# A change to a kernel

A Trainium2 kernel in Tile. Each change is traced through the code before it is run; then its result is given, and at the end why.

## The inputs

From the reference program:

~~~python
kernel_name = 'mk_gnn_preln_d4_gnn_r8_9f9e7b'
~~~

The reference program's inputs, by name, type and shape:

~~~text
x: float32 [512, 512]
src: int32 [16384]
dst: int32 [16384]
L0_gnn_Wq: float32 [512, 512]
L0_gnn_bq: float32 [512]
L0_gnn_Wk: float32 [512, 512]
L0_gnn_bk: float32 [512]
L0_gnn_Wv: float32 [512, 512]
L0_gnn_bv: float32 [512]
L0_gnn_Wo: float32 [512, 512]
L0_gnn_bo: float32 [512]
L0_gnn_W1: float32 [512, 1024]
L0_gnn_b1: float32 [1024]
L0_gnn_W2: float32 [1024, 512]
L0_gnn_b2: float32 [512]
L0_gnn_g1: float32 [512]
L0_gnn_be1: float32 [512]
L0_gnn_g2: float32 [512]
L0_gnn_be2: float32 [512]
L1_gnn_wc: float32 [512, 512]
L1_gnn_wn: float32 [512, 512]
L1_gnn_bias: float32 [512]
L2_gnn_gate_W: float32 [512, 4]
L2_gnn_gate_b: float32 [4]
L2_gnn_Wl: float32 [4, 2, 512, 512]
L2_gnn_bl: float32 [4, 2, 512]
L2_gnn_Wr: float32 [4, 2, 512, 512]
L3_gnn_W: float32 [512, 512]
L3_gnn_b: float32 [512]
~~~

## The kernel

This version passes the check below. Parts that the changes do not touch are left out, as marked.

~~~python
from contextlib import ExitStack
import concourse.bass as bass
import concourse.tile as tile
from concourse import mybir
from concourse.masks import make_identity
from concourse._compat import with_exitstack
F32 = mybir.dt.float32
F16 = mybir.dt.float16
BF16 = mybir.dt.bfloat16
R = mybir.dt.float32r
I32 = mybir.dt.int32
AF = mybir.ActivationFunctionType
ALU = mybir.AluOpType
AX = mybir.AxisListType
PSUM = bass.MemoryType.PSUM
P = 128
N = 512
D = 512
E = 16384
NB = N // P
KB = D // P
H = 8
HD = D // H
FF = 2 * D
FB = FF // P
NX = 4
NCH = E // P
# ... lines 28 to 33 stand in the diff
    x, src, dst, Wq, bq, Wk, bk, Wv, bv, Wo, bo, W1, b1, W2, b2, g1, be1, g2, be2,
    wc, wn, bias1, gate_W, gate_b, Wl, bl, Wr, W3, b3, out,
):
    nc = tc.nc
    const = ctx.enter_context(tc.tile_pool(name="const", bufs=1))
    wpool = ctx.enter_context(tc.tile_pool(name="wpool", bufs=5))
    bcp = ctx.enter_context(tc.tile_pool(name="bcp", bufs=6))
    small = ctx.enter_context(tc.tile_pool(name="small", bufs=4))
    rows = ctx.enter_context(tc.tile_pool(name="rows", bufs=2))
    ps_mm = tc.alloc_tile_pool(name="ps_mm", bufs=2, space=PSUM)
    ps_lo = tc.alloc_tile_pool(name="ps_lo", bufs=2, space=PSUM)
    ps_sc = tc.alloc_tile_pool(name="ps_sc", bufs=1, space=PSUM)
    banks = [(ps_mm, "mm"), (ps_mm, "mm"), (ps_lo, "lo")]
    taken = [0]
    def bank(name):
        pool, tag = banks[taken[0] % len(banks)]
        taken[0] += 1
        return pool.tile([P, 512], F32, tag=tag, name=name)
    nc.scalar.preload_act_table_set("natural_log_exp_and_others")
    sd_i = const.tile([P, 2, NCH], I32, name="sd_i")
    xs = const.tile([P, NB, D], F32, name="xs")
# ... lines 55 to 59 left out
    BQ, BK, B1, BL, G1, BE1 = 0, 4, 8, 16, 32, 36
    def load_vecs():
        at = 0
# ... lines 63 to 72 left out
        t = bcp.tile([P, 512], F32, tag="bc", name=name)
# ... lines 74 to 76 left out
    wq = load_w(Wq, "wq", nc.scalar)
# ... lines 78 to 88 left out
    g1_b, be1_b = load_bc(g1, "g1_b"), load_bc(be1, "be1_b")
    w1 = [load_w(W1[:, i * 512:(i + 1) * 512], f"w1_{i}") for i in range(2)]
    w2 = [load_w(W2[i * 512:(i + 1) * 512, :], f"w2_{i}") for i in range(2)]
    b2_b, g2_b, be2_b = load_bc(b2, "b2_b"), load_bc(g2, "g2_b"), load_bc(be2, "be2_b")
    ones = const.tile([P, 1], F32, name="ones")
    nc.vector.memset(ones, 1.0)
    iota_h = const.tile([P, M], F16, name="iota_h")
    iota8 = const.tile([P, P, 8], F16, name="iota8")
    with tc.tile_pool(name="iotap", bufs=1) as iotap:
        iota8_i = iotap.tile([P, P, 8], I32, name="iota8_i")
        nc.gpsimd.iota(iota8_i, pattern=[[1, P], [0, 8]], base=0, channel_multiplier=0)
        nc.vector.tensor_copy(iota8, iota8_i)
        iota_i = iotap.tile([P, M], I32, name="iota_i")
        nc.gpsimd.iota(iota_i, pattern=[[1, M]], base=0, channel_multiplier=0)
# ... lines 103 to 105 left out
    minus_r = const.tile([P, P], R, name="minus_r")
    nc.vector.tensor_scalar(minus_r, ident, -1.0, None, op0=ALU.mult)
    ones_f = const.tile([P, P], F32, name="ones_f")
    nc.vector.memset(ones_f, 1.0)
    ones_r = const.tile([P, P], R, name="ones_r")
    nc.vector.tensor_copy(ones_r, ones_f)
    tri_i = const.tile([P, NX, NX], I32, name="tri_i")
    nc.gpsimd.iota(tri_i, pattern=[[1, NX], [-1, NX]], base=0, channel_multiplier=0)
    tri = const.tile([P, NX, NX], F32, name="tri")
    nc.vector.tensor_scalar(tri, tri_i, 0.0, None, op0=ALU.is_gt)
    h = const.tile([P, NB, D], F32, name="h")
    hT = const.tile([P, KB, N], F32, name="hT")
# ... lines 118 to 123 left out
    def rsqrt_end(ve, r0, n, name):
# ... lines 125 to 127 left out
        nc.vector.tensor_scalar(t, t, -0.5, 1.5, op0=ALU.mult, op1=ALU.add)
        rs = small.tile([P, n], F32, tag=f"rs{n}", name=f"rs_{name}")
        nc.vector.tensor_mul(rs, t, r0)
        return rs
    def stats_begin(some, name):
        n = len(some)
        mv = small.tile([P, n, 2], F32, tag=f"mv{n}", name=f"mv_{name}")
        for i, row in enumerate(some):
            st = small.tile([P, 6], F32, tag="st", name=f"st_{name}_{i}")
            nc.vector.bn_stats(st, row)
            nc.vector.bn_aggr(mv[:, i, :], st)
        ve = small.tile([P, n], F32, tag=f"ve{n}", name=f"ve_{name}")
        nc.vector.tensor_scalar(ve, mv[:, :, 1], EPS, None, op0=ALU.add)
        return mv, rsqrt_begin(ve, n, name)
    def stats_end(begun):
        return begun[0], rsqrt_end(*begun[1])
    def stats(some, name):
        return stats_end(stats_begin(some, name))
    def norm_relu_begin(blocks, name):
        mv, begun = stats_begin([xs[:, b, :] for b in blocks], f"{name}{blocks[0]}")
        ts = []
        for i, b in enumerate(blocks):
            t = rows.tile([P, D], F32, tag="r0", name=f"nr_{name}{b}")
            nc.vector.tensor_scalar(t, xs[:, b, :], mv[:, i, 0:1], 0.0, op0=ALU.subtract, op1=ALU.max)
            ts.append(t)
        return ts, begun
    def norm_relu_end(blocks, name, begun, first=None):
        rs = rsqrt_end(*begun[1])
        for i, b in enumerate(blocks):
            nc.scalar.activation(h[:, b, :], begun[0][i], AF.Copy, scale=rs[:, i:i + 1])
            if first is not None:
                nc.scalar.activation(first, begun[0][i], AF.Copy, scale=rs[:, i:i + 1])
    def norm_relu(blocks, name, first=None):
        norm_relu_end(blocks, name, norm_relu_begin(blocks, name), first)
    def turn(dst_t, src_t, b, name):
        p = bank(f"tp_{name}{b}")
        for k in range(KB):
            nc.tensor.transpose(p[:, k * P:(k + 1) * P], src_t[:, b, k * P:(k + 1) * P], ident)
        nc.scalar.copy(dst_t[:, :, b * P:(b + 1) * P], p.rearrange("p (k n) -> p k n", k=KB))
    def mm(p, pairs):
        for i, (a, c) in enumerate(pairs):
            nc.tensor.matmul(p, a, c, start=(i == 0), stop=(i == len(pairs) - 1))
    def blk(t, k, j):
        return t[:, k, j * P:(j + 1) * P]
    vecs = const.tile([P, 40], F32, name="vecs")
    ffp = tc.alloc_tile_pool(name="ffp", bufs=1)
    att = tc.alloc_tile_pool(name="att", bufs=1)
# ... lines 175 to 182 stand in the diff
    C = deg_p.tile([P, NB, N], R, name="C")
    ideg_b = deg_p.tile([P, N], F32, name="ideg_b")
    cnt = deg_p.tile([P, NB], F32, name="cnt")
    ct_p = tc.alloc_tile_pool(name="ct_p", bufs=1, side="right")
    CT = ct_p.tile([P, NB, N], R, name="CT")
    W = N // 2
    LEFT, RIGHT = slice(0, W), slice(W, N)
    def first_norm(blocks, begun):
        mv, rs = stats_end(begun)
        nb = small.tile([P, 2], F32, tag="nb", name=f"nb{blocks[0]}")
        nc.vector.scalar_tensor_tensor(nb, mv[:, :, 0], -1.0, rs, op0=ALU.mult, op1=ALU.mult)
        for i, b in enumerate(blocks):
            nc.scalar.activation(h[:, b, :], xs[:, b, :], AF.Relu, bias=nb[:, i:i + 1], scale=rs[:, i:i + 1])
    def project_mm(w, off, j, cols):
        p = bank(f"pqk{off}_{j}_{cols.start}")[:, :W]
        mm(p, [(blk(w, k, j), hT[:, k, cols]) for k in range(KB)])
        return p
    def project_out(p, t, off, j, cols):
        nc.scalar.activation(t[:, j, cols], p, AF.Identity, bias=vecs[:, off + j:off + j + 1])
    def project(w, t, off, j, cols):
        project_out(project_mm(w, off, j, cols), t, off, j, cols)
    AHEAD = 12
    cps = ps_lo.tile([P, M], F32, tag="lo", name="cps")
# ... lines 206 to 208 left out
    def row_act(c):
        if c < NCH and c % 16 in (5, 10, 15):
            dist = ohp.tile([P, M], F16, tag="dist", bufs=2, name=f"dist{c}")
            nc.scalar.activation(dist, iota_h, AF.Abs, bias=nsrc[:, c:c + 1])
            by_act[c] = ohp.tile([P, M], BF16, tag="oha", bufs=5, name=f"oha{c}")
            nc.scalar.activation(by_act[c], dist, AF.Relu, bias=dw_f[:, c:c + 1], scale=ndw[:, c:c + 1])
    def count(c):
        if c % 8 == 0:
            ohd[0] = ohp.tile([P, P, 8], F16, tag="ohd", bufs=3, name=f"ohd{c}")
            nc.vector.tensor_tensor(ohd[0], iota8, dlow_h[:, None, c:c + 8].to_broadcast([P, P, 8]), op=ALU.is_equal)
        if c in by_act:
            ohs = by_act.pop(c)
        else:
            ohs = ohp.tile([P, M], BF16, tag="ohs", name=f"ohs{c}")
            nc.vector.tensor_scalar(ohs, iota_h, src_f[:, c:c + 1], dw_f[:, c:c + 1],
                                    op0=ALU.is_equal, op1=ALU.mult)
        nc.tensor.matmul(cps, ohd[0][:, :, c % 8], ohs, start=(c == 0), stop=(c == NCH - 1))
    def turn_vecs():
        pv = bank("pv")
        nc.tensor.transpose(pv[:, :40], vec_r, ident[:40, :40])
        nc.scalar.copy(vecs, pv[:, :40])
# ... lines 230 to 236 stand in the diff
        for j in range(KB):
            for g in range(2):
                o = g * HD
# ... lines 240 to 255 stand in the diff
        for g in (slice(0, 4), slice(4, 8)):
# ... lines 257 to 285 stand in the diff
        if b == 0:
            aps[hf] = [ps_lo.tile([P, 2, W], F32, tag="lo", name=f"aps{hf}_{k}") for k in range(2)]
        for j in range(KB):
# ... lines 289 to 302 stand in the diff
            nc.tensor.matmul(p, blk(hT, k, b), wv[:, k, :], start=(k == 0), stop=(k == KB - 1))
# ... lines 304 to 313 stand in the diff
        for k in range(2):
            nc.scalar.copy(qT[:, 2 * k:2 * k + 2, hf * W:(hf + 1) * W], aps[hf][k])
    def wo_mm(b, p, ks):
        for k in ks:
            nc.tensor.matmul(p, blk(qT, k, b), wo[:, k, :], start=(k == 0), stop=(k == KB - 1))
    def residual(p, b, name):
        y = rows.tile([P, D], F32, tag="r0", name=f"{name}{b}")
        nc.vector.tensor_add(y, p, h[:, b, :])
        return y
    def count_turn(b):
        p = bank(f"pc{b}")
        for j in range(NB):
            nc.tensor.transpose(p[:, j * P:(j + 1) * P], blk(CT, j, b).bitcast(F32), ident)
        return lambda: nc.scalar.activation(C[:, b, :], p, AF.Copy, accum_out=cnt[:, b:b + 1])
    def norm1(b, y, mv, rs, i=0):
        nc.vector.tensor_scalar(h[:, b, :], y, mv[:, i, 0:1], rs[:, i:i + 1], op0=ALU.subtract, op1=ALU.mult)
    def turn1(hf):
        ps = [bank(f"tp_h1_{hf}_{i}").rearrange("p (k n) -> p k n", k=2) for i in range(2)]
        for i in range(2):
            for k in range(KB):
                nc.tensor.transpose(ps[k // 2][:, k % 2, i * P:(i + 1) * P], h[:, 2 * hf + i, k * P:(k + 1) * P], ident)
        for k in range(KB):
            nc.scalar.activation(hT[:, k, hf * W:(hf + 1) * W], ps[k // 2][:, k % 2, :], AF.Identity,
                                 bias=vecs[:, BE1 + k:BE1 + k + 1], scale=vecs[:, G1 + k:G1 + k + 1])
    def affine1(b):
        nc.vector.tensor_mul(h[:, b, :], h[:, b, :], g1_b)
        nc.vector.tensor_add(h[:, b, :], h[:, b, :], be1_b)
    ffT = {}
    def ff_up_mm(hf, f):
        if f == 0:
            ffT[hf] = ffp.tile([P, FB, W], F32, tag="ffT", name=f"ffT{hf}")
        p = bank(f"pff{hf}_{f}").rearrange("p (i n) -> p i n", i=2)
        for i in range(2):
            mm(p[:, i, :], [(blk(w1[f // 4], k, (f + i) % 4), hT[:, k, hf * W:(hf + 1) * W]) for k in range(KB)])
        return p
    def ff_up_out(hf, f, p):
        for i in range(2):
            nc.scalar.activation(ffT[hf][:, f + i, :], p[:, i, :], AF.Relu,
                                 bias=vecs[:, B1 + f + i:B1 + f + i + 1])
    def ff_up(hf, f):
        ff_up_out(hf, f, ff_up_mm(hf, f))
    def ff_down(b, p, fs):
        c = (b % 2) * P
        for f in fs:
            nc.tensor.matmul(p, ffT[b // 2][:, f, c:c + P], w2[f // 4][:, f % 4, :], start=(f == 0), stop=(f == FB - 1))
    def norm2_a(b, y):
        mv, begun = stats_begin([y], f"l2_{b}")
        t = rows.tile([P, D], F32, tag="r1", name=f"t2_{b}")
        nc.vector.scalar_tensor_tensor(t, y, mv[:, 0, 0:1], g2_b, op0=ALU.subtract, op1=ALU.mult)
        return t, begun
    def norm2_b(b, t, begun):
        rs = rsqrt_end(*begun)
        nc.vector.scalar_tensor_tensor(xs[:, b, :], t, rs, xs[:, b, :], op0=ALU.mult, op1=ALU.add)
        return norm_relu_begin((b,), "n1_")
    def norm2_c(b, begun):
        norm_relu_end((b,), "n1_", begun)
    def add_be2(b):
# ... lines 371 to 377 stand in the diff
                nc.vector.tensor_scalar(di[:, g, :], vi, at, (1 << DIGIT) - 1,
                                        op0=ALU.logical_shift_right, op1=ALU.bitwise_and)
            else:
                nc.vector.tensor_scalar(di[:, g, :], vi, at, None, op0=ALU.logical_shift_right)
                nc.vector.tensor_reduce(top, di[:, g, :], axis=AX.X, op=ALU.max)
# ... lines 383 to 389 stand in the diff
        nc.vector.tensor_reduce(most, sq, axis=AX.X, op=ALU.max)
        nc.vector.tensor_scalar(deg[:, NB + 1:NB + 2], most, 2.0 ** 34, float(4 * E), op0=ALU.is_ge, op1=ALU.mult)
    def check_mm():
        pall = bank("pall")
        nc.tensor.matmul(pall[:1, :NB + 2], ones, deg, start=True, stop=True)
        return pall
    def check_out(pall):
        total = const.tile([1, 1], F32, name="total")
        nc.vector.tensor_reduce(total, pall[:1, :NB + 2], axis=AX.X, op=ALU.add)
        nc.vector.tensor_scalar(flag, total, float(E), None, op0=ALU.not_equal)
    ET = mybir.EngineType
    with tc.manual_schedule(engines={ET.PE, ET.DVE, ET.Activation}):
        pk = {}
        first = [(wk, kT, BK, j, LEFT) if i == 0 else (wq, qT, BQ, j, LEFT) for j in range(KB) for i in range(2)]
        first += [(wk, kT, BK, j, RIGHT) for j in range(2)]
        slow_i = const.tile([P, NCH], I32, name="slow_i")
        nc.vector.tensor_scalar(slow_i, sd_i[:, 0, :], M - 1, None, op0=ALU.bitwise_and)
        src_f = const.tile([P, NCH], F32, name="src_f")
        nc.vector.tensor_copy(src_f, slow_i)
        dlow_i = const.tile([P, NCH], I32, name="dlow_i")
# ... lines 410 to 412 left out
        shi = const.tile([P, NCH], I32, name="shi")
        nc.vector.tensor_scalar(shi, sd_i[:, 0, :], 8, None, op0=ALU.logical_shift_right)
        dw_i = const.tile([P, NCH], I32, name="dw_i")
        nc.vector.tensor_scalar(dw_i, sd_i[:, 1, :], 7, None, op0=ALU.logical_shift_right)
        nc.vector.scalar_tensor_tensor(dw_i, dw_i, 2.0, shi, op0=ALU.mult, op1=ALU.add)
        nc.vector.tensor_scalar(dw_i, dw_i, float(DIGIT), 127.0, op0=ALU.mult, op1=ALU.add)
# ... lines 419 to 421 left out
        nc.vector.tensor_scalar(nsrc, src_f, -1.0, None, op0=ALU.mult)
        ndw = const.tile([P, NCH], F32, name="ndw")
        nc.vector.tensor_scalar(ndw, dw_f, -1.0, None, op0=ALU.mult)
        for c in range(NCH):
# ... lines 426 to 439 left out
            if c in (27, 30):
                turn(hT, h, 2 + (c - 27) // 3, "h0_")
            i, at = divmod(c - 17, 9)
            if 0 <= i < len(first):
                w, t, off, j, cols = first[i]
                if at == 0:
                    pk[i] = project_mm(w, off, j, cols)
                elif at == 5:
                    project_out(pk[i], t, off, j, cols)
            if c == NCH - 8:
                scores(0)
            if c >= 3:
                row_act(c + AHEAD)
            count(c)
        ohp.release()
        soft = tc.alloc_tile_pool(name="soft", bufs=2, reuse_waits="tile")
        vi = soft.tile([P, M], I32, tag="vi", bufs=1, name="vi")
# ... lines 457 to 627 stand in the diff
            begun.append((y, stats_begin([y], f"l1_{2 + i}")))
        for i in range(2):
            y, st = begun[i]
            mv, rs = stats_end(st)
# ... lines 632 to 651 stand in the diff
        ideg = const.tile([P, NB], F32, name="ideg")
        icnt = const.tile([P, NB], F32, name="icnt")
        nanf = const.tile([P, NB], F32, name="nanf")
        nc.vector.tensor_scalar(ideg, deg[:, :NB], 1.0, None, op0=ALU.max)
        nc.vector.reciprocal(ideg, ideg)
        isd1 = const.tile([P, NB], F32, name="isd1")
        nc.vector.tensor_scalar(isd1, deg[:, :NB], 1.0, None, op0=ALU.add)
        rs4 = rsqrt_end(*rsqrt_begin(isd1, NB, "isd"))
        isd = const.tile([P, NB], F32, name="isd")
        nc.vector.tensor_copy(isd, rs4)
        nc.vector.tensor_scalar(icnt, cnt, 1.0, None, op0=ALU.max)
        nc.vector.reciprocal(icnt, icnt)
        nc.vector.reciprocal(nanf, cnt)
        nc.vector.tensor_scalar(nanf, nanf, 0.0, None, op0=ALU.mult)
        ff_up(1, 4)
        ff_up(1, 6)
        banks[:] = [(ps_mm, "mm")]
        turn(hT, h, 0, "h2_")
        turn(hT, h, 1, "h2_")
        banks[:] = [(ps_x, "x")]
        p2, p3 = bank("pf22"), bank("pf23")
        ff_down(2, p2, range(FB))
        y = residual(p2, 2, "y2")
        n1 = norm2_b(2, *norm2_a(2, y))
        norm2_c(2, n1)
        ff_down(3, p3, range(FB))
        y23 = residual(p3, 3, "y2")
    soft.release()
    att.release()
    ps_x.release()
    ps_lo.release()
    ps_mm.release()
    ps = tc.alloc_tile_pool(name="ps", bufs=8, space=PSUM, reuse_waits="tile")
    banks[:] = [(ps, "ps")]
    ffp.release()
    def split_hi(hi, lo, full):
        nc.scalar.copy(hi, full)
# ... lines 689 to 695 left out
    def quarter(t, a, b):
        return t[:, 2 * a:2 * a + 2, W * b:W * (b + 1)]
# ... lines 698 to 723 left out
    def product(p, i, some, fresh=False):
        for m in range(2):
            for l, r in some:
                for k in range(2):
                    nc.tensor.matmul(p[:, m, :], l[i][:, k, m * P:(m + 1) * P], r[i][:, k, :], start=fresh,
                                     stop=(k == 1), skip_group_check=True)
                    fresh = False
    def plus(x, p, y=None):
        t = uu.tile([P, 2, W], F32, tag="u", name="u_sum") if y is None else y
        nc.vector.tensor_add(t, p, x)
        return t
    def seven(name, terms, first, result):
        pa, pb, pc = (halves(f"{name}_{i}") for i in "abc")
# ... lines 737 to 750 left out
    def sums_tile(name):
        return ws.tile([P, 3, 2, W], F32, tag="ws", name=f"ws_{name}")
    def weights0(e):
        l = []
        for nm, src_w in (("wr0", Wr), ("wl0", Wl)):
            w = load_w(src_w[e, 0], f"{nm}_{e}")
            l.append(left_sums(w, sums_tile(f"{nm}_{e}")))
# ... lines 758 to 760 left out
    pair = main.tile([P, 2, NB, D], F32, tag="pair", name="pair")
    beta = pair.bitcast(R)
    hs = main.tile([P, 2, NB, D], R, tag="hs", name="hs")
    def beta_quarter(i, j, value):
        return split_hi(*(beta[:, g, 2 * i:2 * i + 2, j * W:(j + 1) * W] for g in range(2)), value)
    def add_bias1(b):
        nc.vector.tensor_add(xs[:, b, :], xs[:, b, :], bias1_b)
    def alpha_mm(b):
        p = bank(f"pal{b}")
        mm(p, [(blk(hT, k, b), wcs[:, k, :]) for k in range(KB)])
        return lambda: nc.vector.tensor_add(xs[:, b, :], p, xs[:, b, :])
    def gamma_mm(b, p=None, some=range(NB)):
        p = bank(f"psu{b}") if p is None else p
        for j in some:
            for i in range(2):
                nc.tensor.matmul(p, blk(CT, j, b), beta[:, i, j, :], start=(j == 0 and i == 0),
                                 stop=(j == NB - 1 and i == 1))
        return lambda: nc.vector.scalar_tensor_tensor(xs[:, b, :], p, icnt[:, b:b + 1], xs[:, b, :],
                                                      op0=ALU.mult, op1=ALU.add)
# ... lines 780 to 785 left out
    def turn_pe(b):
# ... lines 787 to 789 left out
        return lambda: nc.scalar.copy(hT[:, :, b * P:(b + 1) * P], p.rearrange("p (k n) -> p k n", k=KB))
    def gates_mm(b):
        mm(pg[:, b * NX:(b + 1) * NX], [(blk(hT, k, b), gw[:, k, :]) for k in range(KB)])
    def around_mm(b):
        for k in range(KB):
            for i in range(2):
                nc.tensor.matmul(pag[k], blk(hs[:, i, :, :], b, k), C[:, b, :], start=(b == 0 and i == 0),
                                 stop=(b == NB - 1 and i == 1))
    with tc.manual_schedule(engines={ET.PE, ET.DVE, ET.Activation}):
        RB, rb = right_steps(wns, sums_tile("wns"))
        ub, last = (uu.tile([P, 2, W], F32, tag="u", name=n) for n in ("u_first", "u_last"))
# ... lines 801 to 807 left out
        nc.scalar.copy(ub, ba)
        a3 = norm2_a(3, y23)
        al = [alpha_mm(0)]
        turn(hT, h, 2, "h2_")
        n3 = norm2_b(3, *a3)
        al.append(alpha_mm(1))
        norm2_c(3, n3)
# ... lines 815 to 832 left out
        al.append(alpha_mm(2))
# ... lines 834 to 848 left out
        al.append(alpha_mm(3))
# ... lines 850 to 859 left out
        psu.append(gamma_mm(3, p3, (0, 1)))
# ... lines 861 to 895 left out
        spair = main.tile([P, 2, NB, D], F32, tag="pair", name="sums")
        sums = spair.rearrange("p g s (k n) -> p g s k n", k=2)
        agT = main.tile([P, KB, N], F32, tag="agT", name="agT")
        XR = [right_sums(hT, sums[:, 0, 0:3], sums[:, 0, 3])]
        for k in range(KB):
            nc.vector.tensor_mul(agT[:, k, :], pag[k], ideg_b)
        XR.append(right_sums(agT, sums[:, 1, 0:3], sums[:, 1, 3]))
# ... lines 903 to 905 left out
    def copied(p):
        t = uu.tile([P, 2, W], F32, tag="u", name="u_first")
        nc.scalar.copy(t, p)
# ... lines 909 to 917 left out
    def hidden(e, ws0):
        eT = two.tile([P, KB, N], F32, tag="eT", name=f"eT{e}")
        def result(i, j, value):
            v = value(None)
            for m in range(2):
                o = BL + e * KB + 2 * i + m
                nc.scalar.activation(eT[:, 2 * i + m, j * W:(j + 1) * W], v[:, m, :], AF.Relu, bias=vecs[:, o:o + 1])
        seven(f"pe{e}", [(ws0[0], XR[0]), (ws0[1], XR[1])], copied, result)
        eTs[e] = eT
    def gates():
        lg = main.tile([P, NB, NX], F32, name="lg")
        nc.vector.tensor_add(lg, pg[:, :NB * NX].rearrange("p (b e) -> p b e", e=NX),
                             gb[:, None, :].to_broadcast([P, NB, NX]))
        rank = main.tile([P, NB, NX], F32, name="rank")
        for b in range(NB):
            lj = lg[:, b, None, :].to_broadcast([P, NX, NX])
            li = lg[:, b, :, None].to_broadcast([P, NX, NX])
            ra = small.tile([P, NX, NX], F32, tag="ra", name=f"ra{b}")
            rb = small.tile([P, NX, NX], F32, tag="rb", name=f"rb{b}")
            nc.vector.tensor_tensor(ra, lj, li, op=ALU.is_gt)
            nc.vector.tensor_tensor(rb, lj, li, op=ALU.is_equal)
            nc.vector.tensor_mul(rb, rb, tri)
            nc.vector.tensor_add(ra, ra, rb)
            nc.vector.tensor_reduce(rank[:, b, :], ra, axis=AX.X, op=ALU.add)
# ... lines 942 to 944 left out
        nc.vector.tensor_sub(gt, lg, g4[:, :, None].to_broadcast([P, NB, NX]))
        nc.scalar.activation(gt, gt, AF.Exp)
        z4 = main.tile([P, NB], F32, name="z4")
        nc.vector.tensor_reduce(z4, gt, axis=AX.X, op=ALU.add)
        nc.vector.reciprocal(z4, z4)
        nc.vector.tensor_mul(gt, gt, z4[:, :, None].to_broadcast([P, NB, NX]))
        nc.vector.scalar_tensor_tensor(gt, rank, 2.0, gt, op0=ALU.is_lt, op1=ALU.mult)
        return gt
    def close(e, b, t, zz, gt):
        q = bank(f"pq{e}_{b}")
        mm(q, [(blk(C, a, b), zz[:, i, a, :]) for a in range(NB) for i in range(2)])
        nc.vector.scalar_tensor_tensor(t, q, ideg[:, b:b + 1], t, op0=ALU.mult, op1=ALU.add)
        r = rows.tile([P, D], F32, tag="r1", name=f"re{e}_{b}")
# ... lines 958 to 960 left out
    def outer(e, w, gt):
# ... lines 962 to 964 left out
        zz = main.tile([P, 2, NB, D], R, tag="hs", name=f"zz{e}")
        def result_z(i, j, value):
            v = value(None)
            hi, lo = (zz[:, g, 2 * i:2 * i + 2, j * W:(j + 1) * W] for g in range(2))
            split(hi, lo, v)
        seven(f"pz{e}", [(L, wl)], copied, result_z)
        te = te_p.tile([P, NB, D], F32, tag="te", name=f"te{e}")
        if e < NX - 1:
            bias = [bl_b[:, None, j * W:(j + 1) * W].to_broadcast([P, 2, W]) for j in range(2)]
            def first_o(p):
                ts = []
                for j in range(2):
                    t = uu.tile([P, 2, W], F32, tag="u", name=f"u_b{e}_{j}")
                    nc.vector.tensor_add(t, p, bias[j])
                    ts.append(t)
                return ts
            def result_o(i, j, value):
                t = te[:, 2 * i:2 * i + 2, j * W:(j + 1) * W]
# ... lines 983 to 987 left out
        for b in range(NB):
            if e == NX - 1:
                p = bank(f"po{e}_{b}")
                mm(p, [(blk(eT, k, b), wr[:, k, :]) for k in range(KB)])
# ... lines 992 to 999 left out
    def weighted(b, w3, b3_b, gs):
        p = bank(f"ph{b}")
        mm(p, [(blk(hT, k, b), w3[:, k, :]) for k in range(KB)])
        t = rows.tile([P, D], F32, tag="r0", name=f"th{b}")
        nc.vector.tensor_add(t, p, b3_b)
        gg = rows.tile([P, D], F32, tag="r1", name=f"gg{b}")
# ... lines 1006 to 1008 left out
    def sums_of(p, b, some, gs):
        for c in some:
            for i in range(2):
                nc.tensor.matmul(p, blk(C, c, b), gs[:, i, c, :], start=(c == 0 and i == 0),
                                 stop=(c == NB - 1 and i == 1))
    def out_of(p, b, parts):
        r = rows.tile([P, D], F32, tag="r1", name=f"rm{b}")
        o = uu.tile([P, 2, W], F32, tag="u", name=f"o{b}").rearrange("p m n -> p (m n)")
        n = D // parts
# ... lines 1018 to 1023 left out
    with tc.manual_schedule(engines={ET.PE}):
# ... lines 1025 to 1028 left out
        a2 = weights0(2)
        outer(0, o0, gt)
        o1 = weights1(1)
        hidden(2, a2)
# ... lines 1033 to 1041 left out
        gs = main.tile([P, 2, NB, D], R, tag="hs", name="gs")
        for b in range(NB):
            nc.vector.tensor_add(blk(C, b, b), blk(C, b, b).bitcast(F32), ident)
            nc.vector.tensor_scalar(xs[:, b, :], xs[:, b, :], nanf[:, b:b + 1], None, op0=ALU.add)
# ... lines 1046 to 1066 left out
):
    nc = tc.nc
    const = ctx.enter_context(tc.tile_pool(name="const", bufs=1))
    wpool = ctx.enter_context(tc.tile_pool(name="wpool", bufs=5))
    bcp = ctx.enter_context(tc.tile_pool(name="bcp", bufs=6))
    ohp = ctx.enter_context(tc.tile_pool(name="ohp", bufs=8))
    small = ctx.enter_context(tc.tile_pool(name="small", bufs=4))
    rows = ctx.enter_context(tc.tile_pool(name="rows", bufs=3))
    ps_acc = ctx.enter_context(tc.tile_pool(name="ps_acc", bufs=4, space=PSUM))
    ps = ctx.enter_context(tc.tile_pool(name="ps", bufs=4, space=PSUM))
    def bank(name):
        return ps.tile([P, 512], F32, tag="ps", name=name)
    sd_i = const.tile([P, 2, NCH], I32, name="sd_i")
    nc.sync.dma_start(sd_i[:, 0, :], src.rearrange("(p c) -> p c", p=P))
    nc.sync.dma_start(sd_i[:, 1, :], dst.rearrange("(p c) -> p c", p=P))
    xs = const.tile([P, NB, D], F32, name="xs")
# ... lines 1083 to 1085 left out
    at = 0
# ... lines 1087 to 1091 left out
    BQ, BK, B1, BL = 0, 4, 8, 16
# ... lines 1093 to 1097 left out
        t = bcp.tile([P, 512], F32, tag="bc", name=name)
        nc.sync.dma_start(t, bass.AP(tensor=v.tensor, offset=v.offset, ap=[[0, P], [1, 512]]))
        return t
    wq = load_w(Wq, "wq")
# ... lines 1102 to 1114 left out
    iota_i = const.tile([P, N], I32, name="iota_i")
    nc.gpsimd.iota(iota_i, pattern=[[1, N]], base=0, channel_multiplier=0)
    iota_h = const.tile([P, N], F16, name="iota_h")
    nc.vector.tensor_copy(iota_h, iota_i)
    tri_i = const.tile([P, NX, NX], I32, name="tri_i")
    nc.gpsimd.iota(tri_i, pattern=[[1, NX], [-1, NX]], base=0, channel_multiplier=0)
    tri = const.tile([P, NX, NX], F32, name="tri")
    nc.vector.tensor_scalar(tri, tri_i, 0.0, None, op0=ALU.is_gt)
    sd_f = const.tile([P, 2, NCH], F32, name="sd_f")
    nc.vector.tensor_copy(sd_f, sd_i)
    h = const.tile([P, NB, D], F32, name="h")
    hT = const.tile([P, KB, N], F32, name="hT")
    def stats(row, name):
        st = small.tile([P, 6], F32, tag="st", name=f"st_{name}")
        nc.vector.bn_stats(st, row)
        mv = small.tile([P, 2], F32, tag="mv", name=f"mv_{name}")
        nc.vector.bn_aggr(mv, st)
        ve = small.tile([P, 1], F32, tag="ve", name=f"ve_{name}")
        nc.vector.tensor_scalar(ve, mv[:, 1:2], EPS, None, op0=ALU.add)
        sq = small.tile([P, 1], F32, tag="sq", name=f"sq_{name}")
        nc.scalar.activation(sq, ve, AF.Sqrt)
        rs = small.tile([P, 1], F32, tag="rs", name=f"rs_{name}")
        nc.vector.reciprocal(rs, sq)
        return mv, rs
    def norm_relu(b, name):
        mv, rs = stats(xs[:, b, :], f"{name}{b}")
        t = rows.tile([P, D], F32, tag="r0", name=f"nr_{name}{b}")
        nc.vector.tensor_scalar(t, xs[:, b, :], mv[:, 0:1], 0.0, op0=ALU.subtract, op1=ALU.max)
        nc.scalar.activation(h[:, b, :], t, AF.Copy, scale=rs)
    def turn(dst_t, src_t, b, name):
# ... lines 1145 to 1147 left out
        nc.scalar.copy(dst_t[:, :, b * P:(b + 1) * P], p.rearrange("p (k n) -> p k n", k=KB))
    def mm(p, pairs):
        for i, (a, c) in enumerate(pairs):
            nc.tensor.matmul(p, a, c, start=(i == 0), stop=(i == len(pairs) - 1))
    def blk(t, k, j):
        return t[:, k, j * P:(j + 1) * P]
    vecs = const.tile([P, 32], F32, name="vecs")
    pv = bank("pv")
    nc.tensor.transpose(pv[:, :32], vec_r, ident[:32, :32])
    nc.scalar.copy(vecs, pv[:, :32])
    cps = [ps_acc.tile([P, 512], F32, tag="acc", name=f"cps{j}") for j in range(NB)]
    for c in range(NCH):
        ohs = ohp.tile([P, N], F16, tag="ohs", name=f"ohs{c}")
        nc.vector.tensor_scalar(ohs, iota_h, sd_f[:, 0, c:c + 1], None, op0=ALU.is_equal)
        ohd = ohp.tile([P, N], F16, tag="ohd", name=f"ohd{c}")
        nc.vector.tensor_scalar(ohd, iota_h, sd_f[:, 1, c:c + 1], None, op0=ALU.is_equal)
# ... lines 1164 to 1168 left out
    CT = const.tile([P, NB, N], F32, name="CT")
    mask = const.tile([P, NB, N], F16, name="mask")
    deg = const.tile([P, NB], F32, name="deg")
    for j in range(NB):
        nc.scalar.activation(CT[:, j, :], cps[j], AF.Copy, accum_out=deg[:, j:j + 1])
        nc.vector.tensor_scalar(mask[:, j, :], CT[:, j, :], 0.0, None, op0=ALU.is_gt)
    def layer0():
        with tc.tile_pool(name="att", bufs=1) as att, tc.tile_pool(name="att2", bufs=2) as att2:
            qT = att.tile([P, KB, N], F32, name="qT")
            kT = att.tile([P, KB, N], F32, name="kT")
            v = att.tile([P, NB, D], F32, name="v")
            aoT = att.tile([P, KB, N], F32, name="aoT")
            for w, t, off in ((wq, qT, BQ), (wk, kT, BK)):
                for j in range(KB):
                    p = bank(f"pqk{off}_{j}")
                    mm(p, [(blk(w, k, j), hT[:, k, :]) for k in range(KB)])
                    nc.scalar.activation(t[:, j, :], p, AF.Identity, bias=vecs[:, off + j:off + j + 1])
            for b in range(NB):
                p = bank(f"pv{b}")
                mm(p, [(blk(hT, k, b), wv[:, k, :]) for k in range(KB)])
                nc.vector.tensor_add(v[:, b, :], p, bv_b)
            aps = [ps_acc.tile([P, 512], F32, tag="acc", name=f"aps{j}") for j in range(KB)]
            def av(b, s):
                for hh in range(H):
                    o = (hh % 2) * HD
                    nc.tensor.matmul(aps[hh // 2][o:o + HD, :], v[:, b, hh * HD:(hh + 1) * HD], s[:, hh, :],
                                     start=(b == 0), stop=(b == NB - 1), skip_group_check=True)
            before = None
            for b in range(NB):
                s = att2.tile([P, H, N], F32, name=f"s{b}", tag="s")
                for hh in range(H):
                    o, j = (hh % 2) * HD, hh // 2
                    p = bank(f"psc{b}_{hh}")
                    nc.tensor.matmul(p, kT[o:o + HD, j, b * P:(b + 1) * P], qT[o:o + HD, j, :], start=True, stop=True)
                    nc.vector.scalar_tensor_tensor(s[:, hh, :], p, 1.0 / 8.0, mask[:, b, :],
                                                   op0=ALU.mult, op1=ALU.mult)
                m = att.tile([P, 4, N], F32, name=f"m{b}", tag="tree")
# ... lines 1206 to 1208 left out
                nc.gpsimd.tensor_sub(s, s, m[:, 0:1, :].to_broadcast([P, H, N]))
                nc.scalar.activation(s, s, AF.Exp)
                z = att.tile([P, 4, N], F32, name=f"z{b}", tag="tree")
# ... lines 1212 to 1215 left out
                nc.vector.tensor_mul(s, s, z[:, 1:2, :].to_broadcast([P, H, N]))
# ... lines 1217 to 1220 left out
            for j in range(KB):
                nc.scalar.copy(aoT[:, j, :], aps[j])
            g1_b, be1_b = load_bc(g1, "g1_b"), load_bc(be1, "be1_b")
            for b in range(NB):
                nc.gpsimd.tensor_add(h[:, b, :], h[:, b, :], bo_b)
            for b in range(NB):
                p = bank(f"pwo{b}")
                mm(p, [(blk(aoT, k, b), wo[:, k, :]) for k in range(KB)])
                y = rows.tile([P, D], F32, tag="r0", name=f"y{b}")
                nc.vector.tensor_add(y, p, h[:, b, :])
                mv, rs = stats(y, f"l1_{b}")
                t = rows.tile([P, D], F32, tag="r1", name=f"t{b}")
# ... lines 1233 to 1269 left out
    b2_b, g2_b, be2_b = load_bc(b2, "b2_b"), load_bc(g2, "g2_b"), load_bc(be2, "be2_b")
# ... lines 1271 to 1282 left out
    for b in range(NB):
# ... lines 1284 to 1287 left out
        mv, rs = stats(y, f"l2_{b}")
        t = rows.tile([P, D], F32, tag="r1", name=f"t2{b}")
# ... lines 1290 to 1372 left out
            r = rows.tile([P, D], F32, tag="r1", name=f"re{e}_{b}")
# ... lines 1374 to 1391 left out
        r = rows.tile([P, D], F32, tag="r1", name=f"rm{b}")
# ... lines 1393 to 1409 left out
def kernel(**inputs):
# ... lines 1411 to 1417 left out
    for name in _INS:
        a = _np.ascontiguousarray(inputs[name])
        arrays[f"in_{name}_dram"] = a
        args.append(nc.dram_tensor(f"in_{name}_dram", a.shape, _mybir.dt.from_np(a.dtype), kind="ExternalInput").ap())
    for i, (shape, dtype) in enumerate(_OUTS):
        dt = _mybir.dt.from_np(_np.dtype(dtype))
        args.append(nc.dram_tensor(f"out_{i}_dram", shape, dt, kind="ExternalOutput").ap())
# ... lines 1425 to 1429 left out
~~~

## The check

Each version is built for the chip and then run in the instruction-level simulator with its race detector on. The run must end, and the outputs must be finite and agree with the reference within bounds. A version can fail by a data race, a semaphore race, a deadlock, NaN or inf, wrong values, a read of memory that it has not written, or a refusal by the build. The simulator fills memory that was never written with NaN and refuses most reads of bytes that still belong to an earlier tile. Tile gives a tile its slot at its first write; tiles of one tag take their slots in the order in which the code first writes them, while other ready work may be reordered; a deadlock over slots is found when the kernel is built.

## Change 1, to the kernel above

~~~diff
--- before.py
+++ after.py
@@ -28,6 +28,8 @@
 EPS = 1e-5
 DIGIT = 3
 M = N // 2
+FAR = 2.0 ** 13
+LEAST = 2.0 ** -64
 @with_exitstack
 def fast(
     ctx: ExitStack, tc: tile.TileContext, flag,
@@ -175,8 +177,7 @@
     qT = att.tile([P, KB, N], F32, name="qT")
     kT = att.tile([P, KB, N], F32, name="kT")
     v = att.tile([P, NB, D], F32, name="v")
-    vs = att.tile([P, 2, NB, D], R, name="vs")
-    none8 = att.tile([P, NB, N], R, name="none8")
+    none = att.tile([P, NB, N], F32, name="none")
     deg = const.tile([P, NB + 2], F32, name="deg")
     sq = const.tile([P, 2 * NB], F32, name="sq")
     deg_p = ctx.enter_context(tc.tile_pool(name="deg_p", bufs=1, side="right", reuse_waits="tile"))
@@ -230,7 +231,7 @@
     def place(i):
         hf, b = divmod(i, NB)
         return hf, b, slice(hf * W, (hf + 1) * W)
-    psc, sm, rz, aps = {}, {}, {}, {}
+    psc, sm, far, rz, aps = {}, {}, {}, {}, {}
     def scores(i):
         hf, b, cols = place(i)
         psc[i] = ps_sc.tile([P, H, W], F32, tag="sc", name=f"psc{i}")
@@ -240,16 +241,20 @@
                 nc.tensor.matmul(psc[i][:, 4 * g + j, :], kT[o:o + HD, j, b * P:(b + 1) * P], qT[o:o + HD, j, cols],
                                  start=(j % 2 == 0), stop=True, skip_group_check=True)
     def maximum(i):
+        hf, b, cols = place(i)
         if i == 0:
-            m = rows.tile([P, D], R, tag="r1", name="m0")[:, :W]
+            m = rows.tile([P, D], F32, tag="r1", name="m0")[:, :W]
         else:
-            m = soft.tile([P, W], R, tag="m", bufs=1, name=f"m{i}")
+            m = soft.tile([P, W], F32, tag="m", name=f"m{i}")
         nc.vector.tensor_reduce(m, psc[i].rearrange("p h n -> p n h"), axis=AX.X, op=ALU.max)
         sm[i] = (soft.tile([P, H, W], F32, tag="s", bufs=3, name=f"s{i}"), m)
+    def maximum_far(i):
+        hf, b, cols = place(i)
+        far[i] = soft.tile([P, W], R, tag="mr", name=f"mr{i}")
+        nc.vector.tensor_add(far[i], sm[i][1], none[:, b, cols])
     def minus_max(i):
-        _, m = sm[i]
         for g in range(H // 2):
-            nc.tensor.matmul(psc[i][:, 2 * g:2 * g + 2, :], minus_r, m[:, None, :].to_broadcast([P, 2, W]),
+            nc.tensor.matmul(psc[i][:, 2 * g:2 * g + 2, :], minus_r, far[i][:, None, :].to_broadcast([P, 2, W]),
                              start=False, stop=True, skip_group_check=True)
     def exponent(i):
         s, m = sm[i]
@@ -257,29 +262,26 @@
             nc.scalar.activation(s[:, g, :], psc[i][:, g, :], AF.Exp, scale=1.0 / 8.0)
     def squares(i):
         _, m = sm[i]
-        nc.scalar.activation(m, m.bitcast(F32), AF.Square, accum_out=sq[:, i:i + 1])
+        nc.scalar.activation(m, m, AF.Square, accum_out=sq[:, i:i + 1])
     def total(i):
         s, _ = sm[i]
-        za = soft.tile([P, 4, W], F32, tag="za", bufs=1, name=f"za{i}")
+        za = soft.tile([P, 4, W], F32, tag="za", bufs=2, name=f"za{i}")
         nc.vector.tensor_add(za, s[:, 0:4, :], s[:, 4:8, :])
         nc.vector.tensor_add(za[:, 0:2, :], za[:, 0:2, :], za[:, 2:4, :])
         z = za[:, 2, :]
-        nc.vector.tensor_add(z, za[:, 0, :], za[:, 1, :])
+        nc.vector.scalar_tensor_tensor(z, za[:, 0, :], H * LEAST, za[:, 1, :], op0=ALU.max, op1=ALU.add)
         r = soft.tile([P, 1, W], F32, tag="r", name=f"r{i}")
         nc.scalar.activation(r[:, 0, :], z, AF.Ln)
         nc.scalar.activation(r[:, 0, :], r[:, 0, :], AF.Exp, scale=-1.0)
         rz[i] = (z, r)
     def weight(i):
-        hf, b, cols = place(i)
         z, r = rz[i]
         nc.vector.scalar_tensor_tensor(z, z, -1.0, r[:, 0, :], op0=ALU.mult, op1=ALU.mult)
         nc.vector.scalar_tensor_tensor(r[:, 0, :], z, 2.0, r[:, 0, :], op0=ALU.add, op1=ALU.mult)
-        nc.vector.scalar_tensor_tensor(r[:, 0, :], CT[:, b, cols].bitcast(F32), 0.0, r[:, 0, :],
-                                       op0=ALU.is_gt, op1=ALU.mult)
         rz[i] = r
     def spread(i):
         s, _ = sm[i]
-        nc.vector.tensor_mul(s, s, rz[i].to_broadcast([P, H, W]))
+        nc.vector.scalar_tensor_tensor(s, s, LEAST, rz[i].to_broadcast([P, H, W]), op0=ALU.max, op1=ALU.mult)
     def gather(i):
         hf, b, cols = place(i)
         s, _ = sm[i]
@@ -289,14 +291,8 @@
             for g in range(2):
                 o = g * HD
                 nc.tensor.matmul(aps[hf][j // 2][o:o + HD, j % 2, :], v[:, b, (2 * j + g) * HD:(2 * j + g + 1) * HD],
-                                 s[:, 4 * g + j, :], start=(b == 0 and j % 2 == 0), stop=False,
+                                 s[:, 4 * g + j, :], start=(b == 0 and j % 2 == 0), stop=(b == NB - 1),
                                  skip_group_check=True)
-    def gather_none(i):
-        hf, b, cols = place(i)
-        for k in range(2):
-            for j in range(KB):
-                nc.tensor.matmul(aps[hf][j // 2][:, j % 2, :], blk(vs[:, k, :, :], b, j), none8[:, b, cols],
-                                 start=False, stop=(b == NB - 1 and k == 1), skip_group_check=True)
     def v_mm(b, p=None, ks=range(KB)):
         p = bank(f"pv{b}") if p is None else p
         for k in ks:
@@ -304,10 +300,6 @@
         return p
     def v_add(b, p):
         nc.vector.tensor_add(v[:, b, :], p, bv_b)
-    def v_high(b):
-        nc.scalar.copy(vs[:, 0, b, :], v[:, b, :])
-    def v_low(b):
-        nc.vector.tensor_sub(vs[:, 1, b, :], v[:, b, :], vs[:, 0, b, :].bitcast(F32))
     def add_bo(b):
         nc.vector.tensor_add(h[:, b, :], h[:, b, :], bo_b)
     def heads_out(hf):
@@ -371,7 +363,7 @@
         nc.vector.tensor_add(xs[:, b, :], xs[:, b, :], be2_b)
     top = const.tile([P, 1], F32, name="top")
     def digits(b):
-        di = soft.tile([P, 2, M], I32, tag="di", bufs=2, name=f"di{b}")
+        di = soft.tile([P, 2, M], I32, tag="di", bufs=4, name=f"di{b}")
         for g in range(2):
             at = DIGIT * (2 * b + g)
             if 2 * b + g < 2 * NB - 1:
@@ -383,7 +375,7 @@
                 nc.vector.tensor_scalar(deg[:, NB:NB + 1], top, float(1 << DIGIT), float(4 * E),
                                         op0=ALU.is_ge, op1=ALU.mult)
         di = di.rearrange("p g n -> p (g n)")
-        nc.vector.tensor_scalar(none8[:, b, :], di, 0.0, 1.0 / H, op0=ALU.is_equal, op1=ALU.mult)
+        nc.vector.tensor_scalar(none[:, b, :], di, 0.0, FAR, op0=ALU.is_equal, op1=ALU.mult)
         return lambda: nc.scalar.activation(CT[:, b, :], di, AF.Copy, accum_out=deg[:, b:b + 1])
     def score_check():
         most = const.tile([P, 1], F32, name="most")
@@ -457,171 +449,161 @@
         banks[:] = [(ps_mm, "mm")]
         maximum(0)
         pk = [project_mm(wk, BK, j, RIGHT) for j in (3, 2)]
-        minus_max(0)
-        project_out(pk[0], kT, BK, 3, RIGHT)
         nc.vector.tensor_copy(vi, cps)
         d = [digits(0)]
+        maximum_far(0)
+        minus_max(0)
+        squares(0)
+        project_out(pk[0], kT, BK, 3, RIGHT)
+        d.append(digits(1))
         d[0]()
         exponent(0)
         project_out(pk[1], kT, BK, 2, RIGHT)
-        squares(0)
-        d.append(digits(1))
-        d[1]()
-        d.append(digits(2))
-        d[2]()
+        d += [digits(2), digits(3)]
         pv = [v_mm(0)]
         scores(1)
+        add_bo(1)
+        for b in (1, 2, 3):
+            d[b]()
         total(0)
-        d.append(digits(3))
-        d[3]()
         v_add(0, pv[0])
-        v_high(0)
+        add_bo(0)
         pv.append(v_mm(1))
+        weight(0)
         maximum(1)
+        maximum_far(1)
         minus_max(1)
+        squares(1)
         exponent(1)
-        squares(1)
-        weight(0)
+        spread(0)
         v_add(1, pv[1])
-        spread(0)
+        p = project_mm(wq, BQ, 2, RIGHT)
+        project_out(p, qT, BQ, 2, RIGHT)
+        scores(2)
+        gather(0)
+        total(1)
+        p = project_mm(wq, BQ, 3, RIGHT)
+        maximum(2)
+        maximum_far(2)
+        minus_max(2)
+        squares(2)
+        project_out(p, qT, BQ, 3, RIGHT)
+        exponent(2)
+        weight(1)
+        spread(1)
         p = project_mm(wq, BQ, 0, RIGHT)
         project_out(p, qT, BQ, 0, RIGHT)
-        scores(2)
-        v_low(0)
-        gather(0)
-        total(1)
-        maximum(2)
-        p = project_mm(wq, BQ, 2, RIGHT)
-        minus_max(2)
-        gather_none(0)
-        exponent(2)
-        squares(2)
-        weight(1)
-        spread(1)
-        project_out(p, qT, BQ, 2, RIGHT)
-        v_high(1)
         scores(3)
+        total(2)
+        p = project_mm(wq, BQ, 1, RIGHT)
+        project_out(p, qT, BQ, 1, RIGHT)
         gather(1)
-        total(2)
         maximum(3)
-        p = project_mm(wq, BQ, 3, RIGHT)
-        project_out(p, qT, BQ, 3, RIGHT)
+        maximum_far(3)
         minus_max(3)
+        squares(3)
         exponent(3)
-        squares(3)
-        v_low(1)
         weight(2)
         spread(2)
-        p = project_mm(wq, BQ, 1, RIGHT)
-        project_out(p, qT, BQ, 1, RIGHT)
-        gather_none(1)
         pv.append(v_mm(2))
+        scores(4)
         total(3)
-        add_bo(0)
-        add_bo(1)
-        scores(4)
         v_add(2, pv[2])
-        v_high(2)
+        add_bo(3)
+        gather(2)
         weight(3)
-        gather(2)
+        pv.append(v_mm(3))
         maximum(4)
-        p = v_mm(3, None, (0, 1))
+        maximum_far(4)
         minus_max(4)
+        squares(4)
         exponent(4)
-        squares(4)
-        v_mm(3, p, (2, 3))
-        v_low(2)
         spread(3)
-        ct = [count_turn(0)]
-        v_add(3, p)
-        v_high(3)
+        v_add(3, pv[3])
+        add_bo(2)
+        gather(3)
+        heads_out(0)
         scores(5)
-        gather_none(2)
-        gather(3)
         total(4)
-        v_low(3)
-        ct[0]()
-        ct.append(count_turn(1))
-        gather_none(3)
-        heads_out(0)
-        maximum(5)
-        weight(4)
-        minus_max(5)
-        exponent(5)
-        ct[1]()
-        squares(5)
-        spread(4)
-        add_bo(2)
-        add_bo(3)
         pw = [bank("pwo0"), bank("pwo1")]
         wo_mm(0, pw[0], range(KB))
-        scores(6)
-        wo_mm(1, pw[1], range(KB))
-        total(5)
+        maximum(5)
+        maximum_far(5)
+        minus_max(5)
+        squares(5)
+        exponent(5)
+        weight(4)
         ys = [residual(pw[0], 0, "y")]
         st = [stats_begin(ys[:1], "l1_0")]
-        maximum(6)
-        weight(5)
-        ct.append(count_turn(2))
-        minus_max(6)
-        exponent(6)
+        wo_mm(1, pw[1], range(KB))
+        spread(4)
+        rs = [stats_end(st[0])]
         ys.append(residual(pw[1], 1, "y"))
         st.append(stats_begin(ys[1:], "l1_1"))
-        ct[2]()
+        scores(6)
+        gather(4)
+        maximum(6)
+        maximum_far(6)
+        ct = [count_turn(0), count_turn(1)]
+        minus_max(6)
+        rs.append(stats_end(st[1]))
+        for b in range(2):
+            norm1(b, ys[b], *rs[b])
+        exponent(6)
+        ct[0]()
+        ct[1]()
+        turn1(0)
+        scores(7)
+        total(5)
         squares(6)
-        gather(4)
-        gather_none(4)
-        for b in range(2):
-            norm1(b, ys[b], *stats_end(st[b]))
-        scores(7)
-        turn1(0)
-        spread(5)
         total(6)
         p = ff_up_mm(0, 0)
         maximum(7)
+        maximum_far(7)
+        squares(7)
+        ff_up_out(0, 0, p)
+        p = ff_up_mm(0, 2)
         minus_max(7)
-        ff_up_out(0, 0, p)
+        exponent(7)
+        ff_up_out(0, 2, p)
+        weight(5)
+        spread(5)
         gather(5)
-        gather_none(5)
-        weight(6)
-        exponent(7)
-        squares(7)
-        p = ff_up_mm(0, 2)
-        spread(6)
         ps_sc.release()
         ps_x = tc.alloc_tile_pool(name="ps_x", bufs=4, space=PSUM, reuse_waits="tile")
         banks[:] = [(ps_x, "x")]
+        weight(6)
+        spread(6)
+        p = ff_up_mm(0, 4)
         total(7)
+        ff_up_out(0, 4, p)
         gather(6)
-        ff_up_out(0, 2, p)
-        gather_none(6)
-        p = ff_up_mm(0, 4)
-        ct.append(count_turn(3))
-        ct[3]()
         weight(7)
         spread(7)
+        ff_up(0, 6)
         gather(7)
-        gather_none(7)
-        ff_up_out(0, 4, p)
         heads_out(1)
-        ff_up(0, 6)
+        nc.vector.tensor_add(be1_b, be1_b, b2_b)
         score_check()
+        for b in range(2):
+            affine1(b)
+        for b in range(NB):
+            add_be2(b)
+        p0 = bank("pf20")
+        ff_down(0, p0, range(FB))
+        banks[:] = [(ps_mm, "mm")]
         pall = check_mm()
+        banks[:] = [(ps_x, "x")]
         check_out(pall)
-        nc.vector.tensor_add(be1_b, be1_b, b2_b)
-        p0 = bank("pf20")
-        ff_down(0, p0, range(1))
         pw = [bank("pwo2"), bank("pwo3")]
         wo_mm(2, pw[0], range(KB))
         wo_mm(3, pw[1], range(KB))
-        pdeg = bank("pdeg")
-        mm(pdeg, [(ones_r, C[:, b, :]) for b in range(NB)])
-        ff_down(0, p0, range(1, FB))
-        nc.vector.tensor_scalar(ideg_b, pdeg, 1.0, None, op0=ALU.max)
-        affine1(0)
-        affine1(1)
-        for b in range(NB):
-            add_be2(b)
+        y0 = residual(p0, 0, "y2")
+        a2 = norm2_a(0, y0)
+        n1 = norm2_b(0, *a2)
+        norm2_c(0, n1)
+        p1 = bank("pf21")
+        ff_down(1, p1, range(FB))
         begun = []
         for i in range(2):
             y = residual(pw[i], 2 + i, "y")
@@ -632,20 +614,21 @@
             norm1(2 + i, y, mv, rs)
         banks[:] = [(ps_mm, "mm")]
         turn1(1)
-        y = residual(p0, 0, "y2")
-        a2 = norm2_a(0, y)
+        for b in (2, 3):
+            count_turn(b)()
         banks[:] = [(ps_x, "x")]
-        p1 = bank("pf21")
-        ff_down(1, p1, range(FB))
-        n1 = norm2_b(0, *a2)
-        norm2_c(0, n1)
-        p = ff_up_mm(1, 0)
         y = residual(p1, 1, "y2")
         a2 = norm2_a(1, y)
+        p = ff_up_mm(1, 0)
         ff_up_out(1, 0, p)
         n1 = norm2_b(1, *a2)
         ff_up(1, 2)
         norm2_c(1, n1)
+        banks[:] = [(ps_mm, "mm")]
+        pdeg = bank("pdeg")
+        mm(pdeg, [(ones_r, C[:, b, :]) for b in range(NB)])
+        nc.vector.tensor_scalar(ideg_b, pdeg, 1.0, None, op0=ALU.max)
+        banks[:] = [(ps_x, "x")]
         for b in (2, 3):
             affine1(b)
         nc.vector.reciprocal(ideg_b, ideg_b)
~~~

### Trace

1. The diff, hunk by hunk.
- Constants `FAR` = 2^13 and `LEAST` = 2^-64 are added.
- Pool `att` loses `vs` (16 KiB) and `none8` (8 KiB) and gains `none` (8 KiB, F32).
- Dict `far` is new. `maximum` writes an F32 `m` (tag "m", now 2 slots). `maximum_far` writes an R tile (tag "mr"), which `minus_max` now reads.
- `squares` drops a bitcast. `total` uses 2 "za" slots and a floor. `weight` drops the CT mask. `spread` floors s.
- `gather` closes its own group; `gather_none`, `v_high` and `v_low` are gone.
- `digits` uses 4 "di" slots and writes `none`.
- The attention/FF schedule is reordered, moving bank tags mm and x.

2. Does the arithmetic still give the old weights? The old masked entry was weight 0 plus `none8` = 1/8 times v. Now a masked entry has psc = s - m - 8192, and with scale 1/8 the exponent is at most about -1024, so s = 0. In `total`, za0 = max(0, 8·2^-64) = 2^-61, and adding za1 = 0 gives z = 2^-61. Ln gives -42.28, and Exp with scale -1 gives about 2^61. The step in `weight` computes (2 - z·r)·r = 2^61. `spread` then gives max(0, 2^-64)·2^61 = 1/8, the same weight. An unmasked entry has z near or above 1, so the floors change it by about 2^-61. Nothing overflows.

3. Does rounding of `far` to R hurt? All eight heads of a pair get the same shift, so it cancels in the softmax. At the guard's limit, sq = 2^34 gives |m| up to 2^17, and the rounding is small beside 8192. `squares` reads `m`, not `far`, so FAR does not trip `score_check`.

4. Operands. `tensor_add(far[i], sm[i][1], none[:, b, cols])` has two F32 SBUF inputs and an R output on VectorE. The matmul pairs R `minus_r` with R `far`, as before. The `scalar_tensor_tensor` in `spread` has one broadcast SBUF input. `none` is written from int32 `di` with F32 output. Every form is ordinary.

5. Who writes `none` before it is read? `digits(0)` comes before `maximum_far(0)`. `digits(1)` follows that, and `digits(2)` and `digits(3)` precede `maximum_far(1)`. Blocks 4..7 reuse b = 0..3 with the right columns, and each `digits(b)` writes all 512. The layout is that of `CT[:, b, :]`, which the old mask used.

6. `squares(i)` overwrites `m` in place. Every call comes after `maximum_far(i)`, including i = 6, where it stands after `total(5)`. It is called for 0..7, so all of `sq` is written. m7's slot was m5's, already squared.

7. Slots under the manual order. Tag "s" has 3: `exponent(3)` needs `gather(0)`, exponent(4) gather(1), exponent(5) gather(2), exponent(6) gather(3), exponent(7) gather(4); each gather is earlier in code. "za" has 2: at `total(6)`, za5 and za6 are live, and `weight(5)` comes before `total(7)`. "r" has 2: r7 needs `spread(5)`, which also precedes `total(7)`; r6 needs `spread(4)`, earlier still. "mr": each is consumed by `minus_max(i)` before the tile two later. "di": four tiles, four slots.

8. ps_sc has one slot. `scores(1)` follows `exponent(0)`, `scores(4)` follows `exponent(3)`, and `scores(7)` follows `exponent(6)`; `exponent(7)` precedes `ps_sc.release()`. No cycle.

9. Tag mm, 2 slots, in order: k3, k2, pv0, pv1, q2, q3, q0, q1, pv2, pv3, pwo0, pwo1, pc0, pc1, the two turn1(0) banks, ff00, ff02, pall, the two turn1(1) banks, pc2, pc3, pdeg. pv1 needs k2's `project_out`: done. q3 needs `v_add(1)`: done. pc0 and pc1 need residuals 0 and 1: both precede `count_turn`. The turn1(0) banks need `ct[0]()` and `ct[1]()`: just before. The second turn1(1) bank needs `check_out(pall)`: earlier. Each closes.

10. Tag x, 4 slots: ff04, ff06, pf20, pwo2, pwo3, pf21, ff10, ff12. pwo3 takes ff04's slot after `ff_up_out(0, 4, p)`. ff10 takes pf20's after `y0`. ff12 takes pwo2's after its residual. Tag lo: `aps[1]` is first written in `gather(4)`, after `heads_out(0)` reads both tiles of aps[0].

11. PSUM bits in `gather`: start is set at b = 0 for j even, for partitions 0-63 and then 64-127. The Trainium skill's PSUM page limits the clearing to the bank and the quadrants written, so the two halves do not disturb each other. j odd finds cleared bits and overwrites. With `gather_none` gone, stop at b = 3 is on the last matmuls; the flag has no observable effect there.

12. Operand order. `scores(2)` needs kT RIGHT for all j: j = 0, 1 were in `first`, and 3 and 2 are projected before `scores(1)`. `scores(4)` needs qT RIGHT: q2, q3, q0, q1 all precede it. v blocks 0..3 are each added before their gathers. `heads_out(0)` overwrites qT LEFT after `scores(3)`. `turn1(0)` overwrites hT LEFT after all projections and `v_mm(3)`. `add_bo` runs once per block, each before its residual.

13. FF part. `affine1(0)` and `affine1(1)` come after `turn1(0)` and before `y0`. `be1_b` gains `b2_b` before either. `ffT1` shares the one ffT slot with ffT0; `ff_down(1, ...)` precedes `ff_up_out(1, 0, p)`. `norm2_c(0)` overwrites h block 0 after `y0` read it. rows "r0" (2): y0, nr0, y2, y3; y3 needs `norm2_c(0)`, earlier. The next y1 needs `norm1(2, ...)`, earlier. `pdeg` reads C after `count_turn(2)` and `count_turn(3)`.

14. Row tiles on TensorE. In `scores`, g = 0 writes banks 0-1 of psc and g = 1 writes banks 2-3, so row tiles 0 and 64 never share a bank. `minus_max` comes after a VectorE read of the whole tile.

15. Space. att falls 16 KiB. soft gains di 4, za 4, m 1 and mr 2 = 11 KiB. The joint stack is 5 KiB lower, and the ohp phase is 16 KiB lower.

16. Weight and bias loads are partly in lines left out. The last reads of wq, wk, wv and bv_b still precede every printed use of w1, w2 and `be2_b`, so no printed wait closes a loop.

17. Weighing. No fault is found. The riskiest new access is the masked softmax through z = 2^-61, closed by the `LEAST` floor in both `total` and `spread`. Next is the reordered bank use, closed by the early `ct[0]()`, `ct[1]()` and `check_out`. A pass is forecast; the remaining risk lies in unseen lines and in Ln at so small an argument.

Verdict before the run: it passes the check (chance of passing: 85 in 100).

### Result

The version passed the check.

## Why change 1 passed

A near version deadlocked:

~~~text
DeadlockException: Deadlock detected!
Tile wcs_1710 (needed by I-1711, InstDMACopy from kernel.py::72) is waiting for a slot of tag 'w' of pool 'wpool' (bufs=5); all of that tag's slots are held by w1_0_122, w1_1_124, w2_0_126, w2_1_128, wo_114.
Tile bl_b0_2235 (needed by I-2236, InstDMACopy from kernel.py::76) is waiting for a slot of tag 'bc' of pool 'bcp' (bufs=6); all of that tag's slots are held by b2_b_130, be1_b_120, be2_b_134, bias1_b_1714, g1_b_118, g2_b_132.
Tile tp_h1_0_0_1205 (needed by I-1207, InstMatmult from kernel.py::326) is waiting for a slot of tag 'mm' of pool 'ps_mm' (bufs=2); all of that tag's slots are held by pc0_1181, pc1_1186.
[cut]
~~~

From that version to this one:

~~~diff
--- before.py
+++ after.py
@@ -551,9 +551,9 @@
             norm1(b, ys[b], *rs[b])
         exponent(6)
+        ct[0]()
+        ct[1]()
         turn1(0)
         scores(7)
         total(5)
-        ct[0]()
-        ct[1]()
         squares(6)
         total(6)
~~~

The riskiest place is tag "mm" of `ps_mm`, which has two slots. `count_turn(0), count_turn(1)` each take a bank, and a `pc` bank is freed only when its returned lambda copies it into `C`. `turn1(0)` then takes two banks of the same tag and ends in `nc.scalar.activation` reads of them.

Under `tc.manual_schedule` with these engines listed, as in this region, TensorE, VectorE and ScalarE keep code order; this rule comes from the code. In the near version `ct[0]()` and `ct[1]()` stood after `turn1(0)`. The transposes waited for slots held by pc0_1181 and pc1_1186, as the message prints for tp_h1_0_0_1205. The ScalarE copies that free those slots stood behind `turn1(0)`'s own activations, which need the transposes. That closes a cycle while building. The waits of wcs_1710 and bl_b0_2235 are likely downstream of it.

In the passing version `ct[0]()` and `ct[1]()` come directly before `turn1(0)`, and both depend only on work already issued. Later, `check_out(pall)` and the `count_turn(b)()` form release their "mm" banks in time.

The new mask also holds: with `FAR` the masked exponentials vanish, and `LEAST` in `total` and `spread` gives 2^-64 times 2^61, which is 1/8.

The trace in hindsight. The forecast was right. Step 9 decided it: it lists the "mm" banks in order and says the `turn1(0)` banks need `ct[0]()` and `ct[1]()`, "just before". The near version's message confirms exactly that dependence.

Step 16 rested partly on weight and bias loads in left-out lines. The result settles it for this version, and with it the doubt of step 17 about Ln at 2^-61, as far as the simulator goes; the chip's Ln at that argument is not run.

To carry over. When a manually ordered schedule is rearranged and a helper returns its PSUM copy-out as a lambda, list the tiles of the tag in code order and check that each lambda is called before the helper that takes the same slot, on every engine involved.
